# A change to a kernel

A Trainium2 kernel in raw Bass. Each change is traced through the code before it is run; then its result is given, and at the end why.

## The inputs

From the reference program:

~~~python
kernel_name = 'mk_rec_standalone_d1_rec_r8_24cf80'
~~~

The reference program's inputs, by name, type and shape:

~~~text
r_target_item: int32 [256, 2]
r_hist_item: int32 [256, 200, 2]
r_neg_hist_item: int32 [256, 200, 2]
r_hist_valid_lens: int32 [256]
r_sparse_feature: int32 [256, 8]
L0_rec_dense_feature: float32 [256, 16]
L0_rec_emb: float32 [12500, 32]
L0_rec_gru_wih: float32 [192, 64]
L0_rec_gru_whh: float32 [192, 64]
L0_rec_gru_bih: float32 [192]
L0_rec_gru_bhh: float32 [192]
L0_rec_augru_wih: float32 [192, 64]
L0_rec_augru_whh: float32 [192, 64]
L0_rec_augru_bih: float32 [192]
L0_rec_augru_bhh: float32 [192]
L0_rec_att_w1: float32 [256, 64]
L0_rec_att_b1: float32 [64]
L0_rec_att_w2: float32 [64, 16]
L0_rec_att_b2: float32 [16]
L0_rec_att_w3: float32 [16, 1]
L0_rec_att_b3: float32 [1]
L0_rec_bn_gamma: float32 [336]
L0_rec_bn_beta: float32 [336]
L0_rec_dnn_w1: float32 [336, 256]
L0_rec_dnn_b1: float32 [256]
L0_rec_dnn_w2: float32 [256, 128]
L0_rec_dnn_b2: float32 [128]
L0_rec_out_w: float32 [128, 1]
L0_rec_out_b: float32 [1]
~~~

## The kernel

This version passes the check below. Parts that the changes do not touch are left out, as marked.

~~~python
from contextlib import ExitStack
import concourse.bass as bass
from concourse import mybir
F32 = mybir.dt.float32
BF16 = mybir.dt.bfloat16
I32 = mybir.dt.int32
U32 = mybir.dt.uint32
ALU = mybir.AluOpType
ACT = mybir.ActivationFunctionType
AX = mybir.AxisListType
B, T, E, V = 256, 200, 32, 12500
D = 2 * E
HALF = D
P = 128
NSP = 8
ND = 16
# ... lines 17 to 20 left out
UN = 8
BODIES = T // UN
# ... lines 23 to 29 stand in the diff
               att_w3, att_b3, bn_par, w1, b1, w2, b2, out_w, out_b, out):
    ctx = ExitStack()
    with ctx:
        def sb(name, shape, dt=F32):
            return ctx.enter_context(nc.sbuf_tensor(name, shape, dt))
        def bank(name):
            return ctx.enter_context(nc.psum_tensor(name, [P, 512], F32))
        def sem(name):
            return ctx.enter_context(nc.semaphore(name))
# ... lines 39 to 45 left out
        def early(shape, dt=F32, rows_=P):
            n = 1
            for k in shape:
                n *= k
            words = n if dt != BF16 else n // 2
            flat = hist_a[:, :, :].rearrange("p k d -> p (k d)")[0:rows_, spare[0]:spare[0] + words]
            spare[0] += words
            assert spare[0] <= (UN + 1 + T) * D
            flat = flat if dt == F32 else flat.bitcast(dt)
            return flat if len(shape) == 1 else flat.rearrange("p (a b) -> p a b", a=shape[0])
# ... lines 56 to 70 left out
        above = early([B])
# ... lines 72 to 74 left out
        ends_i = sb("ends_i", [1, 2], I32)
        ends_f = sb("ends_f", [1, 2])
# ... lines 77 to 90 stand in the diff
        ab2 = sb("ab2", [P, 1])
        aw3 = sb("aw3", [P, 8])
# ... lines 93 to 106 left out
        att_bc = sb("att_bc", [P, 2 * UN, 2 * D])
        r_t = sb("r_t", [P, 2 * D])
        z_t = sb("z_t", [P, 2 * D])
        az_t = sb("az_t", [P, 2 * D])
        m_t = sb("m_t", [P, 2 * D])
        n_t = sb("n_t", [P, 2 * D])
        v_t = sb("v_t", [P, 2 * D])
        keep_t = sb("keep_t", [P, 2 * D])
        state = sb("state", [P, 2, 2 * D])
# ... lines 116 to 136 left out
        bank_r = [bank(f"bank_r{q}") for q in range(2)]
        bank_z = [bank(f"bank_z{q}") for q in range(2)]
        bank_n = [bank(f"bank_n{q}") for q in range(2)]
        turn_bank = [bank_r[1], bank_z[1]]
        bank_1 = bank("bank_1")
        bank_2 = bank("bank_2")
        att_dram = nc.dram_tensor("att_dram", [2, 2, 2 * T + UN, D], F32, kind="Internal").ap()
        s_ints = sem("s_ints")
        s_weights = sem("s_weights")
        s_dnn = sem("s_dnn")
        s_consts = sem("s_consts")
# ... lines 148 to 159 left out
        s_filed = sem("s_filed")
        s_permt = sem("s_permt")
        s_permc = sem("s_permc")
        s_query = sem("s_query")
# ... lines 164 to 169 stand in the diff
        s_l1 = [sem(f"s_l1_{c}") for c in range(2)]
        s_l1q = [sem(f"s_l1q_{c}") for c in range(2)]
# ... lines 172 to 182 left out
        s_hist = sem("s_hist")
        s_stored = sem("s_stored")
# ... lines 185 to 187 left out
        s_feat = sem("s_feat")
        s_dt = sem("s_dt")
# ... lines 190 to 215 left out
        alone = Steps("alone")
        aug_a = Steps("aug_a")
        gru_b = Steps("gru_b")
        both = Steps("both")
        def cols(tile, pair, off=0, u=0):
            if not pair:
                return tile[:, off + u % 2 * D:off + (u % 2 + 1) * D]
            four = tile[:, off:off + 4 * D].rearrange("p (k d) -> p k d", d=D)
            return four[:, 0:4:3, :] if u % 2 == 0 else four[:, 1:3, :]
        def chain_cols(c, off, u):
            at = off + (u % 2 if c == 0 else 1 - u % 2) * D
            return slice(at, at + D)
        def own(tile, pair):
            return tile[:, :].rearrange("p (c d) -> p c d", d=D) if pair else tile[:, 0:D]
        def blocks(tile, first, n):
            flat = tile[:, :, :].rearrange("p k d -> p (k d)")
            return flat[:, bass.ds(limited(first * D, 0, flat.shape[1] - n * D), n * D)]
        def b_slot(top, u):
            return top - 1 - u
        def pair_of_states(c, base, u):
            return blocks(hist_a, base + (UN + 1 + u), 2) if c == 0 else blocks(slot_x, b_slot(base, u + 1), 2)
        def pair_of_inputs(c, base, u):
            return blocks(slot_x, base + u, 2) if c == 0 else blocks(slot_x, b_slot(base, u + 1), 2)
# ... lines 239 to 251 left out
        def _(sp):
            sp.dma_start(lrow_i, lens_row).then_inc(s_ints, 16)
# ... lines 254 to 260 stand in the diff
            sp.dma_start(ab2[:, :], att_b2).then_inc(s_weights, 16)
            sp.dma_start(aw3[:, :], att_w3).then_inc(s_weights, 16)
            sp.dma_start(ab3[:, :], att_b3).then_inc(s_weights, 16)
# ... lines 264 to 308 left out
            at = held(sp, "first_at", (n_b & 1) * UN, 0, UN)
            load_att(1, 0, at, s_bc_both)
            with sp.Fori(0, n_rest) as i:
                first_a = held(sp, "next_a", (n_b + i + 1) * UN, UN, 2 * T)
                first_b = held(sp, "next_b", (i + 1) * UN, UN, T)
                at = held(sp, "next_at", ((n_b + i + 1) & 1) * UN, 0, UN)
                sp.wait_ge(both.az_ok, i * UN + 1)
                sp.wait_ge(s_bc, n_b * 32 + 32)
# ... lines 317 to 324 left out
        def _(pool):
            nc.gpsimd.memset(ident[:, :], 0.0).then_inc(s_consts, 1)
# ... lines 327 to 332 stand in the diff
                           allow_small_or_imprecise_dtypes=True).then_inc(s_consts, 1)
            nc.gpsimd.iota(pos_rank[:, 0:P], pattern=[[1, P]], base=0, channel_multiplier=0,
                           allow_small_or_imprecise_dtypes=True).then_inc(s_consts, 1)
            nc.gpsimd.iota(pos_rank[:, P:B], pattern=[[-1, P]], base=B - 1, channel_multiplier=0,
                           allow_small_or_imprecise_dtypes=True).then_inc(s_consts, 1)
            nc.gpsimd.iota(slot_no[:, :], pattern=[[1, T]], base=0, channel_multiplier=0,
                           allow_small_or_imprecise_dtypes=True).then_inc(s_consts, 1)
# ... lines 340 to 386 left out
        def _(pe):
            mm = nc.tensor.matmul
            pe.wait_ge(s_perm, 1)
            for c in range(2):
                for k in range(2):
                    last = mm(bank_r[c][:, 0:IDX + MISC], perm[:, k, c * P:(c + 1) * P],
# ... lines 393 to 395 left out
            for k in range(2):
                last = mm(bank_z[0][0:1, k * P:(k + 1) * P], ends[:, k:k + 1], ident[:, :], start=True, stop=True)
            last.then_inc(s_sorted, 1)
            for c in range(2):
                for k in range(2):
                    last = nc.tensor.transpose(bank_n[c][:, k * P:(k + 1) * P], perm[:, k, c * P:(c + 1) * P],
                                               ident[:, :])
            last.then_inc(s_permt, 1)
            pe.wait_ge(s_dnn, 128)
            for k in range(2):
                last = mm(bank_2[0:ND, 256:512], dense_sb[:, k, :], perm[:, k, :], start=k == 0, stop=k == 1)
            last.then_inc(s_dt, 1)
            def turn(m, k, q):
                pe.wait_ge(s_pair[2 * k + q], m * 64 + 64)
                if q == 0 and not (isinstance(m, int) and m == 0):
                    pe.wait_ge(s_filed, m * 8 + (4 * k - 3))
# ... lines 412 to 431 stand in the diff
                pe.wait_ge(s_qh[c], m)
                pe.wait_ge(s_a1[c], m)
                to = bank_1[:, 0:P]
                mm(to, aw1[:, 1, :], states, start=True, stop=False)
                mm(to, aw1[:, 3, :], qh[:, p % 2, :, :], start=False, stop=True).then_inc(s_l1[c], 1)
            def att_layer2(c, p, m):
                pe.wait_ge(s_a1[c], m + 1)
                mm(bank_2[:, 0:P], aw2[:, p, :], att1[:, :], start=p == 0, stop=p == 3,
                   skip_group_check=True).then_inc(s_l2[c], 1)
            def att_layer3(c, body1):
# ... lines 442 to 447 stand in the diff
                for q in range(2):
                    turn(0, k, q)
            pe.wait_ge(s_filed, 5)
            seed_rz(0, GRU, 0, pair_of_inputs(0, 0, 0))
            seed_n(0, GRU, 0, pair_of_inputs(0, 0, 0))
            pe.wait_ge(s_target, 64)
            nc.tensor.transpose(bank_1[:, 0:P], target[:, :, :].rearrange("p c d -> p (c d)"),
                                ident[:, :]).then_inc(s_query, 1)
            pe.wait_ge(s_qcopy, 4)
            pe.wait_ge(s_feat, 1)
            for c in range(2):
                last = mm(bank_2[:, c * D:(c + 1) * D], aw1[:, 0, :], query[c][:, :], start=True, stop=True)
            last.then_inc(s_hq, 1)
            pe.wait_ge(s_hqs, 2)
            n_slots, n_more = bounds(pe)
            n_b = pe.snap(n_more + 1)
            def phase1(i, turning):
# ... lines 465 to 473 stand in the diff
                        turn(i + 1, u // 4, u // 2 % 2)
                    if u == 2:
                        att_layer3(0, i + 1)
                    m = i * 4 + (u // 2 + 1)
                    if u % 2 == 0:
                        att_layer1(0, pair_behind(0, base, base - UN, u), (u // 2 - 1) % 4, m)
# ... lines 480 to 485 left out
                    if u % 2 == 0:
                        if u == 2:
                            pe.wait_ge(s_filed, i * 8 + 9)
# ... lines 489 to 503 left out
            def att_turn(c, bank_):
                pe.wait_ge(s_prob[c], 1)
                flat = prob[:, :, :].rearrange("p s t -> p (s t)")
                for k in range(4):
                    n = min(P, 2 * T - k * P)
# ... lines 509 to 533 stand in the diff
                    att_layer1(0, pair_of_states(0, T - UN, UN - 2), 3, BODIES * 4 + 1)
                if u == 1:
                    att_layer2(0, 3, BODIES * 4 + 1)
                if u == 2:
                    att_layer3(0, BODIES + 1)
                if u == 4:
# ... lines 540 to 546 stand in the diff
                    att_layer1(1, pair_behind(1, first_top, None, u - 1), u // 2 - 1, u // 2)
                if u == 4:
# ... lines 549 to 553 left out
            with pe.Fori(0, n_more) as j:
                i = pe.snap(limited(j + 1, 1, BODIES - 1))
                base, ba = pe.snap(j * UN + UN), pe.snap(j * UN)
                top = pe.snap(limited(n_slots * UN - base, UN, 2 * T))
                for u in range(UN):
                    chain_step(aug_a, 0, AUG, u, ba + (u + 1))
                    if u % 2 == 0:
                        chain_seed(gru_b, 1, GRU, base + u, pair_of_inputs(1, top, u))
                    else:
# ... lines 563 to 575 stand in the diff
            first = pe.snap(sp_min(pe, "first_pair", done, T - UN))
            for u in range(UN):
                chain_step(aug_a, 0, AUG, u, ba + (u + 1))
# ... lines 579 to 586 left out
                if u == 0:
                    pe.wait_ge(gru_b.state_ok, n_b * UN + 1)
# ... lines 589 to 598 left out
                if u % 2 and u < UN - 1:
                    chain_seed(aug_a, 0, AUG, ba + (u + 1), pair_of_states(0, ba, u + 1))
            n_rest = pe.snap(sp_max(pe, BODIES - n_b, n_b))
            with pe.Fori(0, n_rest) as i:
                base = pe.snap(sp_min(pe, "pair", (n_b + i) * UN, T - UN))
                begun = pe.snap(i * UN)
                top = pe.snap(limited(n_slots * UN - begun, UN, 2 * T))
# ... lines 606 to 612 stand in the diff
                    h = state[:, u % 2, :]
                    add_state(cols(bank_n[q], True, 4 * D, u), gw[:, 9 + N_, :], h).then_inc(both.n_mm, 1)
                    add_state(cols(bank_z[q], True, 0, u), gw[:, 9 + Z_, :], h).then_inc(both.z_mm, 1)
                    if u % 2 == 0:
                        seed_all(1 - q, AUG, 0, pair_of_states(0, base, u + 2))
# ... lines 618 to 621 left out
            for c in range(2):
                for k in range(2):
                    last = nc.tensor.transpose(bank_1[:, (2 * c + k) * P:(2 * c + k + 1) * P],
                                               sparse[:, c, k * P:(k + 1) * P], ident[:, :])
            last.then_inc(s_spt, 1)
            pe.wait_ge(s_norm, 1)
            for m in range(2):
                for k, rows_ in enumerate((P, P, D + ND)):
                    last = mm(bank_r[m][:, 0:B], w1_sb[0:rows_, k, m * P:(m + 1) * P], fnorm[k][0:rows_, :],
# ... lines 631 to 645 left out
        def _(act):
            A = nc.scalar.activation
            def file_piece(m, k, n):
# ... lines 649 to 652 left out
                dst = slot_x[s * D:(s + 1) * D, bass.ds(m * UN + (4 * k + e), 2, step=2), :]
                A(dst, src, ACT.Copy).then_inc(s_filed, 1)
            def sig_r(s, bank_, u, pair, t1):
                act.wait_ge(s.r_mm, t1)
                A(own(r_t, pair), cols(bank_, pair, 0, u), ACT.Sigmoid).then_inc(s.r_ok, 1)
            def sig_z(s, bank_, u, pair, t1):
                act.wait_ge(s.z_mm, t1)
                A(own(z_t, pair), cols(bank_, pair, 0, u), ACT.Sigmoid).then_inc(s.z_ok, 1)
            def tanh(s, bank_, u, pair, t1):
                act.wait_ge(s.pre_ok, t1)
                A(own(n_t, pair), cols(bank_, pair, 0, u), ACT.Tanh).then_inc(s.n_ok, 1)
            def att_relu1(c, m):
                act.wait_ge(s_l1q[c], m)
                act.wait_ge(s_l2[c], m)
                A(att1[:, :], bank_1[:, 0:P], ACT.Relu).then_inc(s_a1[c], 1)
            def att_relu2(c, seen):
                act.wait_ge(s_l2[c], seen)
# ... lines 670 to 676 stand in the diff
                last = A(perm_t[:, c, :], bank_n[c][:, 0:B], ACT.Copy)
            last.then_inc(s_permc, 1)
            act.wait_ge(s_dt, 1)
            A(feat[2][D:D + ND, :], bank_2[0:ND, 256:512], ACT.Copy).then_inc(s_feat, 1)
# ... lines 681 to 689 left out
            n_b = act.snap(n_more + 1)
            def phase1(i, turning):
                base = act.snap(i * UN) if not isinstance(i, int) else i * UN
# ... lines 693 to 715 left out
            def exps(c):
                act.wait_ge(s_max[c], 1)
                for s in range(2):
                    last = A(prob[:, s, :], score[c][:, s, UN:], ACT.Exp, bias=smx[:, s:s + 1],
                             accum_out=ssum[:, s:s + 1])
                last.then_inc(s_exp[c], 1)
# ... lines 722 to 735 stand in the diff
                    att_relu2(0, BODIES * 4 + 2)
                if u == 3:
# ... lines 738 to 740 left out
            with act.Fori(0, n_more) as j:
                i = act.snap(limited(j + 1, 1, BODIES - 1))
                base, ba = act.snap(j * UN + UN), act.snap(j * UN)
# ... lines 744 to 750 left out
            ba = act.snap(limited(n_more * UN, UN, T - UN))
# ... lines 752 to 766 left out
            A(std[:, :], mv[:, :, 1], ACT.Sqrt).then_inc(s_std, 1)
            act.wait_ge(s_h1, 1)
            for m in range(2):
                A(h1[:, m, :], bank_r[m][:, 0:B], ACT.Relu, bias=b1_sb[:, m:m + 1]).then_inc(s_h1c, 1)
            act.wait_ge(s_h2, 1)
            A(h2[:, :], bank_z[0][:, 0:B], ACT.Relu, bias=b2_sb[:, :]).then_inc(s_h2c, 1)
        @block.vector
        def _(dve):
            v = nc.vector
            count = [0]
            def link(ins):
                count[0] += 1
# ... lines 779 to 785 stand in the diff
            link(v.tensor_scalar(key_col[:, 0:1], iota_p[:, :], 0.0, None, ALU.add))
            link(v.tensor_scalar(key_col[:, 1:2], iota_p[:, :], float(P), None, ALU.add))
            link(v.scalar_tensor_tensor(key_col[:, :], lcol_i[:, :], float(B), key_col[:, :], ALU.mult, ALU.add))
# ... lines 789 to 795 left out
            at = IDX + MISC - 1
# ... lines 797 to 819 left out
            n_b = dve.snap(n_more + 1)
# ... lines 821 to 823 left out
            for f in range(2):
                link(v.tensor_tensor(rows[:, f, 0:T], srt[:, 0, 0:IDX].rearrange("p (k f) -> p f k", f=2)[:, f, :],
                                     from_b[:, 0:T, f], ALU.subtract))
                link(v.tensor_tensor(rows[:, f, 0:T], rows[:, f, 0:T], keep_a, ALU.mult))
                link(v.tensor_tensor(slot_idx[:, 0:T, f], rows[:, f, 0:T], from_b[:, 0:T, f], ALU.add))
            v.memset(slot_idx[:, 2 * T:, :], 0)
# ... lines 830 to 856 stand in the diff
            v.memset(hist_a[:, UN + 1 + T:, :], 0.0)
            v.memset(qh[:, :, :, :], 0.0)
            v.memset(att1[:, :], 0.0)
            v.memset(att2[:, :], 0.0)
# ... lines 861 to 867 stand in the diff
                v.memset(v_t[:, k:k + 1], 0.0).then_inc(free, 1)
            v.memset(z_t[:, :], 0.0).then_inc(s_setup, 1)
            dve.wait_ge(s_hq, 1)
            for c in range(2):
                v.tensor_scalar(hq[c][:, :], bank_2[:, c * D:(c + 1) * D], ab1[:, :], None,
                                ALU.add).then_inc(s_hqs, 1)
            def sums(s, bank_, u, pair, t1):
                dve.wait_ge(s.r_ok, t1)
                dve.wait_ge(s.n_mm, t1)
                v.tensor_tensor(own(m_t, pair), cols(bank_, pair, 4 * D, u), own(r_t, pair),
                                ALU.mult).then_inc(s.mul_ok, 1)
                dve.wait_ge(s.mul_ok, t1)
                v.tensor_tensor(cols(bank_, pair, 0, u), own(m_t, pair), cols(bank_, pair, 0, u),
                                ALU.add).then_inc(s.pre_ok, 1)
# ... lines 882 to 892 stand in the diff
                dve.wait_ge(both.z_ok, t1)
                a = blocks(att_bc, flip * (UN * 2) + 2 * u, 2)
# ... lines 895 to 927 stand in the diff
                                ALU.mult).then_inc(s_qh[c], 1)
            def att_add_query(c, m):
                twice = hq[c][:, :].rearrange("p (o d) -> p o d", o=1).to_broadcast([P, 2, D])
                to = bank_1[:, 0:P].rearrange("p (o d) -> p o d", o=2)
                dve.wait_ge(s_l1[c], m)
                v.tensor_tensor(to, to, twice, ALU.add).then_inc(s_l1q[c], 1)
            def file_scores(c, i, body1):
                dve.wait_ge(s_l3[c], body1)
                src = bank_2[:, P:P + 8].rearrange("p (g s) -> p s g", s=2)
                for e in range(2):
                    at = e if c == 0 else 1 - e
                    to = limited(i * UN + at, 0, T + at)
                    last = v.tensor_copy(score[c][:, :, bass.ds(to, 4, step=2)], src[e * D:(e + 1) * D])
                last.then_inc(s_sc[c], 1)
            def masks(c):
                for s in range(2):
                    last = v.tensor_scalar(mask[:, s, :], slot_no[0:D, 0:T], len_f[:, c, s:s + 1], None, ALU.is_lt)
# ... lines 945 to 952 left out
            def normalise(c):
                dve.wait_ge(s_exp[c], 1)
                link(v.reciprocal(ssum[:, :], ssum[:, :]))
                for s in range(2):
                    last = v.scalar_tensor_tensor(prob[:, s, :], prob[:, s, :], ssum[:, s:s + 1], mask[:, s, :],
                                                  ALU.mult, ALU.mult)
                last.then_inc(s_prob[c], 1)
            def copy_turned(c, bank_):
# ... lines 961 to 963 left out
                v.tensor_copy(prob_t[0:left, 3, :], bank_[0:left, 3 * D:4 * D]).then_inc(s_ptc[c], 1)
            masks(0)
            def phase1(i):
                base = dve.snap(i * UN) if not isinstance(i, int) else i * UN
                for u in range(UN):
                    t1 = base + (u + 1)
                    sums(alone, bank_n[u // 2 % 2], u, False, t1)
# ... lines 971 to 977 stand in the diff
                        dve.wait_ge(s_hist, base + (u + 2))
                        att_query(0, pair_behind(0, base, None, u + 1), u // 2)
# ... lines 980 to 987 left out
            v.memset(state[:, 0, D:2 * D], 0.0).then_inc(gru_b.state_ok, 1)
            v.memset(state[:, 0, 0:D], 0.0).then_inc(aug_a.state_ok, 1)
            first_top = limited(n_slots * UN, T + UN, 2 * T)
            for u in range(UN):
                def between():
                    if u % 2 == 0:
                        dve.wait_ge(s_stored, u + 2)
# ... lines 995 to 1001 stand in the diff
                    file_scores(0, BODIES, BODIES + 1)
                    score_max(0)
# ... lines 1004 to 1009 left out
            with dve.Fori(0, n_more) as j:
                i = dve.snap(limited(j + 1, 1, BODIES - 1))
                base, ba = dve.snap(j * UN + UN), dve.snap(j * UN)
                top = dve.snap(limited(n_slots * UN - base, UN, 2 * T))
                flip = dve.snap(j & 1)
                dve.wait_ge(s_bc, i * 32)
                for u in range(UN):
                    def between():
                        if u % 2 == 0:
                            dve.wait_ge(s_stored, base + (u + 2))
                            att_query(1, pair_behind(1, top, top + UN, u), (u // 2 - 1) % 4)
                        else:
# ... lines 1022 to 1035 stand in the diff
                if u == 1:
                    att_add_query(1, n_b * 4)
                if u == 3:
                    file_scores(1, n_b, n_b)
# ... lines 1040 to 1044 left out
            dve.wait_ge(aug_a.state_ok, n_b * UN + 1)
            dve.wait_ge(s_bc, n_b * 32 + 32)
            link(v.memset(state[:, 0, D:2 * D], 0.0))
            v.tensor_copy(v_t[:, :], state[:, 0, :]).then_inc(both.v_ok, 1)
            v.memset(keep_t[:, :], 0.0).then_inc(both.keep_ok, 1)
            v.memset(m_t[:, :], 0.0).then_inc(both.state_ok, 1)
            n_rest = dve.snap(sp_max(dve, BODIES - n_b, n_b))
            with dve.Fori(0, n_rest) as i:
                begun = dve.snap(i * UN)
                flip = dve.snap((n_b + i) & 1)
# ... lines 1055 to 1102 left out
def kernel(**inputs):
# ... lines 1104 to 1109 left out
    two = lambda a: np.ascontiguousarray(a.reshape(2, P, -1).transpose(1, 0, 2))
    ints = np.concatenate([hist.reshape(B, -1), x["r_target_item"], x["r_sparse_feature"], lens[:, None],
                           hist[:, ::-1].reshape(B, -1)], axis=1)
    gate_w, gate_b = [], []
# ... lines 1114 to 1129 left out
    three = lambda a: np.ascontiguousarray(pad(a[order]).reshape(3, P, -1).transpose(1, 0, 2))
    arrays = {
        "lens_row": np.broadcast_to(lens[None, :], (P, B)),
        "lens_col": lens.reshape(2, P).T,
        "ints": two(ints),
# ... lines 1135 to 1141 stand in the diff
        "att_b2": np.concatenate([x["L0_rec_att_b2"]] * 8)[:, None],
        "att_w3": aw3,
        "att_b3": np.broadcast_to(x["L0_rec_att_b3"][None, :], (D, 1)),
        "bn_par": three(np.stack([x["L0_rec_bn_gamma"], x["L0_rec_bn_beta"]], axis=1)),
# ... lines 1146 to 1160 left out
~~~

## The check

Each version is built for the chip and then run in the instruction-level simulator with its race detector on. The run must end, and the outputs must be finite and agree with the reference within bounds. A version can fail by a data race, a semaphore race, a deadlock, NaN or inf, wrong values, a read of memory that it has not written, or a refusal by the build. The simulator fills memory that was never written with NaN and refuses most reads of bytes that still belong to an earlier tile.

## Change 1, to the kernel above

~~~diff
--- before.py
+++ after.py
@@ -23,7 +23,7 @@
 SLOTS = 2 * T
 MISC = 2 + NSP + 1
 IDX = 2 * T
-WARM = 2
+WARM = 1
 R_, Z_, N_ = 0, 1, 2
 GRU, AUG = 0, 1
 def build_dien(nc, lens_row, lens_col, ints, dense, emb, gate_w, gate_b, att_w1, att_b1, att_w2, att_b2,
@@ -77,14 +77,14 @@
         table_call = sb("table_call", [P, 1])
         past_stage = sb("past_stage", [P, 1])
         ident = sb("ident", [P, P])
-        ones_b = sb("ones_b", [P, P], BF16)
         gw = sb("gw", [P, 12, P])
-        minus_r = sb("minus_r", [P, P])
-        gb = early([12, P], rows_=3)
-        gbs = early([8, P], rows_=3)
-        gbr = early([8, P], rows_=3)
-        gb1 = early([8, P], BF16, rows_=3)
-        bias_w = sb("bias_w", [P, 8, P], BF16)
+        minus_r = sb("minus_r", [P, 2, P])
+        gb_col = sb("gb_col", [P, 12])
+        bias_col = sb("bias_col", [P, 8])
+        parts = early([3, 8])
+        part_b = early([8], BF16)
+        bias_t = sb("bias_t", [P, P], BF16)
+        pick = sb("pick", [P, 8, P], BF16)
         aw1 = sb("aw1", [P, 4, P])
         ab1 = sb("ab1", [P, 1])
         aw2 = sb("aw2", [P, 4, P])
@@ -164,6 +164,8 @@
         s_qcopy = sem("s_qcopy")
         s_hq = sem("s_hq")
         s_hqs = sem("s_hqs")
+        s_parts = sem("s_parts")
+        s_bt = sem("s_bt")
         s_setup = sem("s_setup")
         s_ztail = sem("s_ztail")
         s_qh = [sem(f"s_qh{c}") for c in range(2)]
@@ -254,7 +256,7 @@
             sp.dma_start(lcol_i[:, :], lens_col).then_inc(s_ints, 16)
             sp.dma_start(raw[:, :, :], ints).then_inc(s_ints, 16)
             sp.dma_start(gw[:, :, :], gate_w).then_inc(s_weights, 16)
-            sp.dma_start(gb[:, :, :], gate_b).then_inc(s_weights, 16)
+            sp.dma_start(gb_col[:, :], gate_b).then_inc(s_weights, 16)
             sp.dma_start(aw1[:, :, :], att_w1).then_inc(s_weights, 16)
             sp.dma_start(ab1[:, :], att_b1).then_inc(s_weights, 16)
             sp.dma_start(aw2[:, :, :], att_w2).then_inc(s_weights, 16)
@@ -327,6 +329,13 @@
             pool.wait_ge(s_consts, 1)
             nc.gpsimd.affine_select(out=ident[:, :], in_=ident[:, :], compare_op=ALU.not_equal, fill=1.0, base=0,
                                     pattern=[[-1, P]], channel_multiplier=1).then_inc(s_consts, 1)
+            nc.gpsimd.memset(pick[:, :, :], 0.0).then_inc(s_consts, 1)
+            pool.wait_ge(s_consts, 3)
+            for k in range(3):
+                nc.gpsimd.affine_select(out=pick[:, :, :], in_=pick[:, :, :], compare_op=ALU.not_equal, fill=1.0,
+                                        base=-8 * k, pattern=[[-1, 8], [0, P]],
+                                        channel_multiplier=1).then_inc(s_consts, 1)
+                pool.wait_ge(s_consts, 4 + k)
             nc.gpsimd.iota(iota_b, pattern=[[1, B]], base=0, channel_multiplier=0,
                            allow_small_or_imprecise_dtypes=True).then_inc(s_consts, 1)
             nc.gpsimd.iota(iota_p[:, :], pattern=[[1, 1]], base=0, channel_multiplier=1,
@@ -412,20 +421,25 @@
                 pair = fetched[:, 4 * k + 2 * q:4 * k + 2 * q + 2, :].rearrange("p k d -> p (k d)")
                 done = nc.tensor.transpose(turn_bank[k][:, P * q:P * (q + 1)], pair, ident[:, :])
                 done.then_inc(s_turned, 1)
+            def add_bias(dst, at, first, n):
+                mm(dst, bias_t[0:24, :], pick[0:24, first:first + n, :], start=at == 0, stop=True,
+                   skip_group_check=True)
             def seed(to, at, bias, w, x):
-                mm(to[:, at:at + P], bias_w[:, bias, :], ones_b[:, :], start=at == 0, stop=w is None,
-                   skip_group_check=True)
-                if w is not None:
-                    mm(to[:, at:at + P], gw[:, w, :], x, start=False, stop=True, skip_group_check=True)
+                add_bias(to[:, at:at + P], at, bias, 1)
+                mm(to[:, at:at + P], gw[:, w, :], x, start=False, stop=True, skip_group_check=True)
             def seed_rz(q, kind, at, x):
                 seed(bank_r[q], at, 4 * kind + R_, 6 * kind + R_, x)
                 seed(bank_z[q], at, 4 * kind + Z_, 6 * kind + Z_, x)
             def seed_n(q, kind, at, x):
-                seed(bank_n[q], at, 4 * kind + 2, 6 * kind + N_, x)
-                seed(bank_n[q], 4 * D + at, 4 * kind + 3, None, None)
+                two = bank_n[q][:, :].rearrange("p (o n) -> p o n", o=2)[:, :, at:at + P]
+                add_bias(two, at, 4 * kind + 2, 2)
+                mm(bank_n[q][:, at:at + P], gw[:, 6 * kind + N_, :], x, start=False, stop=True,
+                   skip_group_check=True)
             def seed_all(q, kind, at, x):
                 seed_rz(q, kind, at, x)
                 seed_n(q, kind, at, x)
+            def seed_plain(to, kind, g, x):
+                mm(to[:, 0:P], gw[:, 6 * kind + g, :], x, start=True, stop=True, skip_group_check=True)
             def add_state(dst, w, h):
                 return mm(dst, w, h, start=False, stop=True, skip_group_check=True)
             def att_layer1(c, states, p, m):
@@ -442,6 +456,13 @@
                 pe.wait_ge(s_a2[c], body1)
                 mm(bank_2[:, P:P + 8], att2[:, :], aw3[:, :], start=True, stop=True,
                    skip_group_check=True).then_inc(s_l3[c], 1)
+            def keep_clock(bank_, n):
+                for _ in range(n):
+                    mm(bank_[:, 0:2 * P], ident[:, :], gw[:, 0:2, :], start=True, stop=True, skip_group_check=True)
+            pe.wait_ge(s_parts, 1)
+            pe.wait_ge(s_feat, 1)
+            nc.tensor.transpose(bank_2[0:24, 0:P], parts.rearrange("p k g -> p (k g)"), ident[:, :]).then_inc(s_bt, 1)
+            keep_clock(bank_1, 8)
             pe.wait_ge(s_setup, 1)
             pe.wait_ge(s_permc, 1)
             for k in range(2):
@@ -465,9 +486,12 @@
                 base = pe.snap(i * UN) if not isinstance(i, int) else i * UN
                 for u in range(UN):
                     q, t1 = u // 2 % 2, base + (u + 1)
+                    pe.wait_ge(alone.keep_ok, t1)
+                    add_state(cols(bank_r[0], False, 0, u), minus_r[:, GRU, :], keep_t[:, 0:D])
+                    pe.wait_ge(alone.v_ok, t1)
+                    add_state(cols(bank_r[0], False, 0, u), gw[:, 3 + R_, :], v_t[:, 0:D]).then_inc(alone.r_mm, 1)
                     pe.wait_ge(alone.state_ok, t1)
                     h = state[:, u % 2, 0:D]
-                    add_state(cols(bank_r[0], False, 0, u), gw[:, 3 + R_, :], h).then_inc(alone.r_mm, 1)
                     add_state(cols(bank_n[q], False, 4 * D, u), gw[:, 3 + N_, :], h).then_inc(alone.n_mm, 1)
                     add_state(cols(bank_z[0], False, 0, u), gw[:, 3 + Z_, :], h).then_inc(alone.z_mm, 1)
                     if turning and u % 2:
@@ -509,25 +533,29 @@
                     last = nc.tensor.transpose(bank_[0:n, k * D:(k + 1) * D], flat[:, k * P:k * P + n],
                                                ident[0:D, 0:D])
                 last.then_inc(s_pt[c], 1)
-            def keep_clock(bank_, n):
-                w = bias_w[:, 0:4, :].rearrange("p g c -> p (g c)")
-                for _ in range(n):
-                    mm(bank_[:, :], ones_b[:, :], w, start=True, stop=True, skip_group_check=True)
             def chain_step(s, c, kind, u, t1):
                 pe.wait_ge(s.state_ok, t1)
                 h = state[:, u % 2, c * D:(c + 1) * D]
                 for to, off, g, done in ((bank_r, 0, R_, s.r_mm), (bank_n, 4 * D, N_, s.n_mm), (bank_z, 0, Z_, s.z_mm)):
                     add_state(to[c][:, chain_cols(c, off, u)], gw[:, 6 * kind + 3 + g, :], h).then_inc(done, 1)
             def chain_seed(s, c, kind, t1, x):
+                chain_seed_rz(s, c, kind, t1, x)
+                chain_seed_n(s, c, kind, t1, x)
+            def chain_seed_rz(s, c, kind, t1, x):
                 pe.wait_ge(s.r_ok, t1)
                 pe.wait_ge(s.z_ok, t1)
-                seed_rz(c, kind, 0, x)
+                seed_plain(bank_r[c], kind, R_, x)
+                seed_plain(bank_z[c], kind, Z_, x)
+            def chain_seed_n(s, c, kind, t1, x):
                 pe.wait_ge(s.n_ok, t1)
-                seed_n(c, kind, 0, x)
+                seed_plain(bank_n[c], kind, N_, x)
+            def chain_first(c, kind, x):
+                for g, to in ((R_, bank_r), (Z_, bank_z), (N_, bank_n)):
+                    seed_plain(to[c], kind, g, x)
             keep_clock(bank_n[0], WARM)
             pe.wait_ge(s_filed, n_slots * 8 + 1)
             first_top = limited(n_slots * UN, T + UN, 2 * T)
-            seed_all(1, GRU, 0, pair_of_inputs(1, first_top, 0))
+            chain_first(1, GRU, pair_of_inputs(1, first_top, 0))
             for u in range(UN):
                 chain_step(gru_b, 1, GRU, u, u + 1)
                 if u == 0:
@@ -540,7 +568,7 @@
                     att_turn(0, bank_r[0])
                 if u == 6:
                     pe.wait_ge(s_ptc[0], 1)
-                    seed_all(0, AUG, 0, pair_of_states(0, 0, 0))
+                    chain_first(0, AUG, pair_of_states(0, 0, 0))
                 if u < 6:
                     keep_clock(bank_n[0], WARM)
                 if u % 2 and u > 1:
@@ -563,13 +591,14 @@
                         if u == 3:
                             att_layer3(1, i)
                         att_layer1(1, pair_behind(1, top, top + UN, u - 1), (u // 2 - 1) % 4, i * 4 + u // 2)
+                        chain_seed_rz(aug_a, 0, AUG, ba + (u + 1), pair_of_states(0, ba, u + 1))
                     chain_step(gru_b, 1, GRU, u, base + (u + 1))
                     if u % 2 == 0:
                         if u == 4:
                             pe.wait_ge(s_sc[1], i)
                         att_layer2(1, (u // 2 - 2) % 4, j * 4 + (u // 2 + 3))
                     else:
-                        chain_seed(aug_a, 0, AUG, ba + (u + 1), pair_of_states(0, ba, u + 1))
+                        chain_seed_n(aug_a, 0, AUG, ba + (u + 1), pair_of_states(0, ba, u + 1))
             ba = pe.snap(limited(n_more * UN, UN, T - UN))
             done = pe.snap(limited(n_b * UN, UN, T))
             last_top = pe.snap(limited(n_slots * UN - ba, UN, 2 * T))
@@ -606,7 +635,7 @@
                 for u in range(UN):
                     q, t1 = 1 - u // 2 % 2, begun + (u + 1)
                     pe.wait_ge(both.keep_ok, t1)
-                    add_state(cols(bank_r[q], True, 0, u), minus_r[:, :], keep_t[:, :])
+                    add_state(cols(bank_r[q], True, 0, u), minus_r[:, AUG, :], keep_t[:, :])
                     pe.wait_ge(both.v_ok, t1)
                     add_state(cols(bank_r[q], True, 0, u), gw[:, 9 + R_, :], v_t[:, :]).then_inc(both.r_mm, 1)
                     pe.wait_ge(both.state_ok, t1)
@@ -670,7 +699,7 @@
                 A(att2[:, :], bank_2[:, 0:P], ACT.Relu, bias=ab2[:, :]).then_inc(s_a2[c], 1)
             def load_gate_functions():
                 A(table_call[:, :], iota_p[:, :], ACT.Sigmoid)
-            act.wait_ge(s_consts, 7)
+            act.wait_ge(s_consts, 11)
             load_gate_functions()
             act.wait_ge(s_permt, 1)
             for c in range(2):
@@ -722,14 +751,16 @@
                 load_gate_functions()
             def chain_step(s, c, u, t1, between=None):
                 mine, at = slice(c * D, (c + 1) * D), chain_cols(c, 0, u)
+                kind = AUG if c == 0 else GRU
+                r_bias, z_bias, n_bias = (bias_col[:, 4 * kind + g:4 * kind + g + 1] for g in range(3))
                 act.wait_ge(s.r_mm, t1)
-                A(r_t[:, mine], bank_r[c][:, at], ACT.Sigmoid).then_inc(s.r_ok, 1)
+                A(r_t[:, mine], bank_r[c][:, at], ACT.Sigmoid, bias=r_bias).then_inc(s.r_ok, 1)
                 if between:
                     between()
                 act.wait_ge(s.z_mm, t1)
-                A(z_t[:, mine], bank_z[c][:, at], ACT.Sigmoid).then_inc(s.z_ok, 1)
+                A(z_t[:, mine], bank_z[c][:, at], ACT.Sigmoid, bias=z_bias).then_inc(s.z_ok, 1)
                 act.wait_ge(s.pre_ok, t1)
-                A(n_t[:, mine], bank_n[c][:, at], ACT.Tanh).then_inc(s.n_ok, 1)
+                A(n_t[:, mine], bank_n[c][:, at], ACT.Tanh, bias=n_bias).then_inc(s.n_ok, 1)
             for u in range(UN):
                 chain_step(gru_b, 1, u, u + 1, (lambda: att_relu1(0, BODIES * 4 + 1)) if u == 1 else None)
                 if u == 1:
@@ -779,7 +810,7 @@
                 ins.then_inc(s_dve, 1)
                 dve.wait_ge(s_dve, count[0])
             dve.wait_ge(s_ints, 48)
-            dve.wait_ge(s_consts, 7)
+            dve.wait_ge(s_consts, 11)
             link(v.tensor_scalar(lrow_i, lrow_i, 0.0, float(T), ALU.max, ALU.min))
             link(v.tensor_scalar(lcol_i[:, :], lcol_i[:, :], 0.0, float(T), ALU.max, ALU.min))
             link(v.scalar_tensor_tensor(key_row, lrow_i, float(B), iota_b, ALU.mult, ALU.add))
@@ -830,27 +861,26 @@
             v.tensor_copy(slot_idx[:, T:2 * T, :].rearrange("p k f -> p (k f)"),
                           from_b[:, T:, :].rearrange("p k f -> p (k f)")).then_inc(s_table, 1)
             dve.wait_ge(s_weights, 128)
-            v.memset(bias_w[:, :, :].rearrange("p g c -> p (g c)").bitcast(F32), 0.0)
-            v.memset(ones_b[:, :], 1.0)
+            v.tensor_scalar(gw[:, Z_, :], gw[:, Z_, :], -1.0, None, ALU.mult)
+            v.tensor_scalar(gw[:, 3 + Z_, :], gw[:, 3 + Z_, :], -1.0, None, ALU.mult)
             for k in range(2):
-                link(v.tensor_tensor(gbs[:, 4 * k:4 * k + 2, :], gb[:, 6 * k:6 * k + 2, :],
-                                     gb[:, 6 * k + 3:6 * k + 5, :], ALU.add))
-                link(v.tensor_copy(gbs[:, 4 * k + 2:4 * k + 3, :], gb[:, 6 * k + 2:6 * k + 3, :]))
-                link(v.tensor_copy(gbs[:, 4 * k + 3:4 * k + 4, :], gb[:, 6 * k + 5:6 * k + 6, :]))
-            link(v.tensor_scalar(gbs[:, Z_, :], gbs[:, Z_, :], -1.0, None, ALU.mult))
-            link(v.tensor_scalar(gw[:, Z_, :], gw[:, Z_, :], -1.0, None, ALU.mult))
-            link(v.tensor_scalar(gw[:, 3 + Z_, :], gw[:, 3 + Z_, :], -1.0, None, ALU.mult))
-            link(v.tensor_scalar(minus_r[:, :], gw[:, 9 + R_, :], -1.0, None, ALU.mult))
-            link(v.tensor_copy(gb1[:, :, :], gbs[:, :, :]))
-            link(v.tensor_scalar(bias_w[0:3, :, :], gb1[:, :, :], ident[0:3, 0:1], None, ALU.mult))
-            link(v.tensor_tensor(gbr[:, :, :], gbs[:, :, :], gb1[:, :, :], ALU.subtract))
-            link(v.tensor_copy(gb1[:, :, :], gbr[:, :, :]))
-            flat_b = bias_w[0:3, :, :].rearrange("p g c -> p (g c)")
-            flat_1 = gb1[:, :, :].rearrange("p g c -> p (g c)")
-            link(v.scalar_tensor_tensor(flat_b, flat_1, ident[0:3, 1:2], flat_b, ALU.mult, ALU.add))
-            link(v.tensor_tensor(gbs[:, :, :], gbr[:, :, :], gb1[:, :, :], ALU.subtract))
-            link(v.tensor_copy(gb1[:, :, :], gbs[:, :, :]))
-            link(v.scalar_tensor_tensor(flat_b, flat_1, ident[0:3, 2:3], flat_b, ALU.mult, ALU.add))
+                v.tensor_scalar(minus_r[:, k, :], gw[:, 6 * k + 3 + R_, :], -1.0, None, ALU.mult)
+                v.tensor_tensor(bias_col[:, 4 * k:4 * k + 2], gb_col[:, 6 * k:6 * k + 2],
+                                gb_col[:, 6 * k + 3:6 * k + 5], ALU.add)
+                v.tensor_copy(bias_col[:, 4 * k + 2:4 * k + 3], gb_col[:, 6 * k + 2:6 * k + 3])
+                last = v.tensor_copy(bias_col[:, 4 * k + 3:4 * k + 4], gb_col[:, 6 * k + 5:6 * k + 6])
+            link(last)
+            link(v.tensor_scalar(bias_col[:, Z_:Z_ + 1], bias_col[:, Z_:Z_ + 1], -1.0, None, ALU.mult))
+            link(v.tensor_copy(part_b, bias_col[:, :]))
+            link(v.tensor_copy(parts[:, 0, :], part_b))
+            link(v.tensor_tensor(parts[:, 2, :], bias_col[:, :], parts[:, 0, :], ALU.subtract))
+            link(v.tensor_copy(part_b, parts[:, 2, :]))
+            link(v.tensor_copy(parts[:, 1, :], part_b))
+            link(v.tensor_tensor(parts[:, 2, :], parts[:, 2, :], parts[:, 1, :], ALU.subtract))
+            link(v.tensor_copy(part_b, parts[:, 2, :]))
+            v.tensor_copy(parts[:, 2, :], part_b).then_inc(s_parts, 1)
+            dve.wait_ge(s_bt, 1)
+            v.tensor_copy(bias_t[0:24, :], bank_2[0:24, 0:P])
             v.tensor_tensor(aw1[:, 1, :], aw1[:, 1, :], aw1[:, 2, :], ALU.subtract)
             v.tensor_tensor(aw1[:, 0, :], aw1[:, 0, :], aw1[:, 2, :], ALU.add)
             v.memset(hist_a[:, 0:UN + 1, :], 0.0)
@@ -861,7 +891,9 @@
             v.memset(feat[2][0:D, :], 0.0)
             v.memset(mv[:, :, :], 0.0)
             v.memset(state[:, 0, :], 0.0)
-            first_counts = [s_filed, s_hist, s_stored, s_stored, alone.state_ok, s_qh[0]]
+            v.memset(keep_t[:, :], 0.0)
+            link(v.memset(v_t[:, :], 0.0))
+            first_counts = [s_filed, s_hist, s_stored, s_stored, alone.state_ok, alone.v_ok, alone.keep_ok, s_qh[0]]
             for c in range(2):
                 first_counts += [s_a1[c], s_l2[c]]
             for k, free in enumerate(first_counts):
@@ -882,11 +914,11 @@
             def kept(s, n, w, before, t1):
                 return v.scalar_tensor_tensor(keep_t[:, 0:n], w[:, 0:n], -1.0, before, ALU.add,
                                               ALU.mult).then_inc(s.keep_ok, 1)
-            def new_state(s, n, w, after, t1, lead):
+            def new_state(s, n, w, after, t1):
                 dve.wait_ge(s.n_ok, t1)
                 v.tensor_tensor(v_t[:, 0:n], w[:, 0:n], n_t[:, 0:n], ALU.mult).then_inc(s.v_ok, 1)
-                dve.wait_ge(s.v_ok, t1 + lead)
-                dve.wait_ge(s.keep_ok, t1 + lead)
+                dve.wait_ge(s.v_ok, t1 + 1)
+                dve.wait_ge(s.keep_ok, t1 + 1)
                 v.tensor_tensor(after, v_t[:, 0:n], keep_t[:, 0:n], ALU.subtract).then_inc(s.state_ok, 1)
             def both_step(u, flip, t1):
                 sums(both, bank_n[1 - u // 2 % 2], u, True, t1)
@@ -895,33 +927,54 @@
                 v.tensor_tensor(az_t[:, :], z_t[:, :], a, ALU.mult).then_inc(both.az_ok, 1)
                 dve.wait_ge(both.az_ok, t1)
                 kept(both, 2 * D, az_t, state[:, u % 2, :], t1)
-                new_state(both, 2 * D, az_t, state[:, (u + 1) % 2, :], t1, 1)
-            def chain_step(s, c, u, t1, flip=None, between=None):
-                mine, w = slice(c * D, (c + 1) * D), (az_t, z_t)[c]
-                before, after = state[:, u % 2, mine], state[:, (u + 1) % 2, mine]
+                new_state(both, 2 * D, az_t, state[:, (u + 1) % 2, :], t1)
+            steps_of, weight = (aug_a, gru_b), (az_t, z_t)
+            def mine(c):
+                return slice(c * D, (c + 1) * D)
+            def op_mul(c, u, t1):
+                s, b = steps_of[c], 4 * (AUG, GRU)[c] + 3
+                dve.wait_ge(s.r_ok, t1)
+                dve.wait_ge(s.n_mm, t1)
+                v.scalar_tensor_tensor(m_t[:, mine(c)], bank_n[c][:, chain_cols(c, 4 * D, u)],
+                                       bias_col[:, b:b + 1], r_t[:, mine(c)], ALU.add, ALU.mult).then_inc(s.mul_ok, 1)
+            def op_pre(c, u, t1):
+                s, to = steps_of[c], bank_n[c][:, chain_cols(c, 0, u)]
+                dve.wait_ge(s.mul_ok, t1)
+                v.tensor_tensor(to, m_t[:, mine(c)], to, ALU.add).then_inc(s.pre_ok, 1)
+            def op_weigh(u, t1, flip):
+                dve.wait_ge(aug_a.z_ok, t1)
+                v.tensor_tensor(az_t[:, mine(0)], z_t[:, mine(0)], blocks(att_bc, flip * (UN * 2) + 2 * u, 1),
+                                ALU.mult).then_inc(aug_a.az_ok, 1)
+            def op_keep(c, u, t1):
+                s = steps_of[c]
+                dve.wait_ge(aug_a.az_ok if c == 0 else gru_b.z_ok, t1)
+                v.scalar_tensor_tensor(keep_t[:, mine(c)], weight[c][:, mine(c)], -1.0, state[:, u % 2, mine(c)],
+                                       ALU.add, ALU.mult).then_inc(s.keep_ok, 1)
+            def op_new(c, u, t1):
+                s = steps_of[c]
+                dve.wait_ge(s.n_ok, t1)
+                if c == 0:
+                    dve.wait_ge(s.az_ok, t1)
+                v.tensor_tensor(v_t[:, mine(c)], weight[c][:, mine(c)], n_t[:, mine(c)], ALU.mult).then_inc(s.v_ok, 1)
+            def op_state(c, u, t1):
+                s = steps_of[c]
                 if c == 1:
                     dve.wait_ge(s_stored, t1)
-                dve.wait_ge(s.r_ok, t1)
-                dve.wait_ge(s.n_mm, t1)
-                v.tensor_tensor(m_t[:, mine], bank_n[c][:, chain_cols(c, 4 * D, u)], r_t[:, mine],
-                                ALU.mult).then_inc(s.mul_ok, 1)
-                dve.wait_ge(s.mul_ok, t1)
-                to = bank_n[c][:, chain_cols(c, 0, u)]
-                v.tensor_tensor(to, m_t[:, mine], to, ALU.add).then_inc(s.pre_ok, 1)
-                dve.wait_ge(s.z_ok, t1)
+                dve.wait_ge(s.v_ok, t1)
+                dve.wait_ge(s.keep_ok, t1)
+                v.tensor_tensor(state[:, (u + 1) % 2, mine(c)], v_t[:, mine(c)], keep_t[:, mine(c)],
+                                ALU.subtract).then_inc(s.state_ok, 1)
+            def chain_step(c, u, t1, flip=None, between=None, whole=True):
+                op_mul(c, u, t1)
+                op_pre(c, u, t1)
                 if c == 0:
-                    v.tensor_tensor(az_t[:, mine], z_t[:, mine], blocks(att_bc, flip * (UN * 2) + 2 * u, 1),
-                                    ALU.mult).then_inc(s.az_ok, 1)
-                    dve.wait_ge(s.az_ok, t1)
-                v.scalar_tensor_tensor(keep_t[:, mine], w[:, mine], -1.0, before, ALU.add,
-                                       ALU.mult).then_inc(s.keep_ok, 1)
+                    op_weigh(u, t1, flip)
+                op_keep(c, u, t1)
                 if between:
                     between()
-                dve.wait_ge(s.n_ok, t1)
-                v.tensor_tensor(v_t[:, mine], w[:, mine], n_t[:, mine], ALU.mult).then_inc(s.v_ok, 1)
-                dve.wait_ge(s.v_ok, t1)
-                dve.wait_ge(s.keep_ok, t1)
-                v.tensor_tensor(after, v_t[:, mine], keep_t[:, mine], ALU.subtract).then_inc(s.state_ok, 1)
+                if whole:
+                    op_new(c, u, t1)
+                    op_state(c, u, t1)
             def att_query(c, states, p):
                 twice = query[c][:, :].rearrange("p (o d) -> p o d", o=1).to_broadcast([P, 2, D])
                 v.tensor_tensor(qh[:, p % 2, :, :], twice, states.rearrange("p (o d) -> p o d", o=2),
@@ -971,7 +1024,7 @@
                     dve.wait_ge(alone.z_ok, t1)
                     kept(alone, D, z_t, state[:, u % 2, 0:D], t1)
                     after = state[:, (u + 1) % 2, 0:D]
-                    new_state(alone, D, z_t, after, t1, 0)
+                    new_state(alone, D, z_t, after, t1)
                     dve.wait_ge(alone.state_ok, t1 + 1)
                     v.tensor_copy(blocks(hist_a, base + (UN + 1 + u), 1), after).then_inc(s_hist, 1)
                     if u % 2:
@@ -995,7 +1048,7 @@
                         att_query(1, pair_behind(1, first_top, None, u), u // 2 - 1)
                     else:
                         att_add_query(1, u // 2)
-                chain_step(gru_b, 1, u, u + 1, None, between if u > 1 else None)
+                chain_step(1, u, u + 1, None, between if u > 1 else None, u < UN - 1)
                 if u == 0:
                     att_add_query(0, BODIES * 4 + 1)
                 if u == 2:
@@ -1022,14 +1075,27 @@
                             if u == 3:
                                 file_scores(1, i, i)
                             att_add_query(1, i * 4 + u // 2)
-                    chain_step(aug_a, 0, u, ba + (u + 1), flip)
-                    chain_step(gru_b, 1, u, base + (u + 1), None, between)
+                    ta, tb = ba + (u + 1), base + (u + 1)
+                    op_mul(0, u, ta)
+                    op_new(1, u - 1, base + u)
+                    op_pre(0, u, ta)
+                    op_state(1, u - 1, base + u)
+                    op_weigh(u, ta, flip)
+                    op_mul(1, u, tb)
+                    op_keep(0, u, ta)
+                    op_new(0, u, ta)
+                    op_pre(1, u, tb)
+                    op_state(0, u, ta)
+                    between()
+                    op_keep(1, u, tb)
+            op_new(1, UN - 1, n_b * UN)
+            op_state(1, UN - 1, n_b * UN)
             ba = dve.snap(limited(n_more * UN, UN, T - UN))
             last_top = dve.snap(limited(n_slots * UN - ba, UN, 2 * T))
             flip = dve.snap(n_more & 1)
             dve.wait_ge(s_bc, n_b * 32)
             for u in range(UN):
-                chain_step(aug_a, 0, u, ba + (u + 1), flip)
+                chain_step(0, u, ba + (u + 1), flip)
                 if u == 0:
                     dve.wait_ge(s_stored, n_b * UN + 2)
                     att_query(1, pair_of_states(1, last_top, UN - 2), 3)
@@ -1135,7 +1201,7 @@
         "dense": two(x["L0_rec_dense_feature"]),
         "emb": x["L0_rec_emb"],
         "gate_w": np.stack(gate_w, axis=1),
-        "gate_b": np.stack([np.stack(gate_b)] * 3),
+        "gate_b": np.stack(gate_b, axis=1),
         "att_w1": np.stack([_twice(w1[k * D:(k + 1) * D]) for k in range(4)], axis=1),
         "att_b1": np.concatenate([x["L0_rec_att_b1"]] * 2)[:, None],
         "att_w2": aw2,
~~~

### Trace

1. Hunks in order.
- `WARM` 2 to 1.
- `ones_b`, `bias_w`, `gb*` go; `minus_r` becomes [P,2,P]; new `gb_col`, `bias_col`, `bias_t`, `pick`; `parts`, `part_b` alias `hist_a`.
- New semaphores `s_parts`, `s_bt`.
- SP loads `gb_col`.
- Pool builds `pick`: four more `s_consts` increments.
- PE: `add_bias`, two-block `seed_n`, `seed_plain`.
- PE: `keep_clock` moves; transpose of `parts` into `bank_2[0:24, 0:P]`; 8 warm matmuls into `bank_1`.
- PE phase1: the r term comes from `keep_t` and `v_t`.
- PE chain seeds become plain; rz and n split.
- `minus_r[:, AUG, :]`.
- ACT: `s_consts` 11; gate biases from `bias_col`.
- DVE: `s_consts` 11; new bias setup; priming of `alone.v_ok`, `alone.keep_ok`.
- DVE: chain split into `op_*` and interleaved.
- Host: `gate_b` is [128,12].

2. `s_consts`. `ident` gives 1, 2; the `pick` memset 3; three selects 4 to 6, each waited. Five iotas give 7 to 11, matching both waits of 11. The select tests p − 8k − g, so `pick[p,g,:]` is 1 for p = g, g+8, g+16. After the transpose, row 8k+g of `bias_t` holds part k of bias g, so `add_bias` sums three parts. Shapes agree.

3. DVE setup, same-engine neighbours. `minus_r` reads `gw` slices 3 and 9; the unlinked negations write slices 1 and 4. These are disjoint. `link(last)` precedes the first read of `bias_col`. Each step of the split into `parts` but the last is linked; the last raises `s_parts`. Is `part_b` rewritten while read? Its reader `tensor_copy(parts[:, 0, :], part_b)` is linked before the rewrite. Closed.

4. `bank_2` transpose. PE waits `s_parts` 1 and `s_feat` 1, so ACT has finished reading `bank_2[0:ND, 256:512]`. DVE reads after `dve.wait_ge(s_bt, 1)`. PE next writes `bank_2` (hq) after `pe.wait_ge(s_setup, 1)`, which DVE raises later. `v.memset(hist_a[:, 0:UN + 1, :], 0.0)` also follows `s_bt`, so `parts` is consumed first. `s_feat` depends on `s_permt` and `s_dt`, both issued earlier on PE: no cycle.

5. `keep_clock(bank_1, 8)` reads `gw[:, 0:2, :]`, including slice 1 negated by DVE. That write precedes the linked chain ending in `s_parts`, which PE waits. `bank_1` is next written by PE itself. The later printed calls write `bank_n[0][:, 0:256]`, with `start=True`.

6. Priming. `link(v.memset(v_t[:, :], 0.0))` precedes the eight-plus memsets `v_t[:, k:k + 1]`, closing that write-after-write. The `keep_t` memset precedes the same link. Both semaphores start at 1, so PE's waits at t1=1 pass, and `new_state` waits t1+1 = 2 at the first step and 201 at the last.

7. Phase1 values. r = −W·keep + W·v = W·(v − keep), the state. Does DVE overwrite `keep_t` or `v_t` while PE reads them? `kept` at t1 follows `sums`, which waits `r_ok` t1, behind `r_mm` t1, attached to the second matmul. The Trainium skill, "TensorE: Matmul & The Clock Gate", states that matmuls complete in program order. Closed. Dropping the `state_ok` wait ahead of the `bank_r[0]` write: ACT's read at t1−1 precedes `n_ok` t1−1, hence `v_ok` t1, but `keep_ok` t1 follows `sums`' `r_ok` wait too. Closed. The `bank_r` seeding in phase1 (lines 480 to 503) is left out.

8. Written bits of `bank_n[c]` columns 256:384. `seed_plain` writes only 0:128 with `start=True`. The Trainium skill, "PSUM — Partial Sum Buffer", states this clears the bits of the whole bank, and a later unflagged matmul overwrites where the bit is clear. The two steps after a seed use `chain_cols(c, 4*D, u)` at 256 and 320, one each, so each overwrites. `op_mul` then adds bias `4*kind+3` before the product with r, and ACT adds bias `4*kind+2` inside Tanh. For `aug_a`, `chain_first` at u=6 follows the last `keep_clock` (u<6). The values hold.

9. `chain_seed_rz(aug_a, ...)` moved ahead of the `gru_b` step at odd u. It waits `r_ok`, `z_ok` at ba+u+1; the readers of `bank_r[0]`, `bank_z[0]` are ACT only. ACT's loop is left out; with A before B, `z_ok` needs `z_mm`, already issued. `chain_seed_n` waits `n_ok`, behind `pre_ok`, behind `op_mul`. Closed.

10. Interleaved DVE loop, trip j=0, u=0: ta=1, tb=9, `base + u`=8.
- `op_mul(0)` waits `aug_a.r_ok` 1. PE needs `aug_a.state_ok` 1 (memset); ACT has finished B step 8, needing `pre_ok` 8, issued in the prologue.
- `op_new(1,-1,8)`, `op_state(1,-1,8)` write `state[:, 0, 64:128]`; `state_ok` becomes 9, which PE's step tb=9 waits.
- PE `chain_seed(gru_b, ..., 8)` needs `n_ok` 8 from ACT: met.
- `op_mul(1,0,9)` needs ACT's `r_ok` 9; ACT first finishes A's Tanh, needing `op_pre(0)`, issued earlier. No cycle.
- Odd u: PE issues `att_layer3(1,i)` and `att_layer1` before the B step. `att_layer1` waits `s_qh`, raised by `between()` at u−1: earlier. `att_add_query` now comes after `op_mul(1,u)`, as in the old order. `file_scores` still precedes PE's `s_sc` wait at u=4.
- Last trip: tb = n_b·8; the tail `op_new`/`op_state` at `n_b * UN` gives `state_ok` n_b·8+1, the value PE waits. One increment per step on every semaphore remains.

11. The moved `s_stored` wait. It now sits in `op_state(1)`, which writes the state slot read by the store of an earlier step. Same value t1, directly before the write. `between()` at even u waits `s_stored` base+u+2. With two primed counts this needs the store of the state after step base+u, written by `op_state(1,u-1)` earlier in this trip. The storing code is left out.

12. Cross-engine write-after-read with the delayed B ops. ACT rewrites `z_t[mine(1)]` at step t+1 after `z_mm` t+1, behind `state_ok` t+1, behind `op_state` t, which waited `v_ok` and `keep_ok` t. `n_t` likewise. `op_keep(1,u,tb)` reads state written by `op_state(1,u-1)`; it waits `z_ok` tb, which follows that `state_ok` through PE and ACT. `op_weigh` rewrites `az_t` after `z_ok` ta, behind `op_state(0)` of the prior step.

13. PSUM bank pairs. DVE on `bank_n[1]` (`op_mul`, `op_pre` tb) against PE: `n_mm` is waited, and the next PE write waits `state_ok` or `n_ok`. The same holds for `bank_n[0]`. `op_mul` has one PSUM tensor input and an SBUF pointer scalar starting in the same quadrant as `r_t`: legal.

14. Space. Added per partition: `pick` 2048 B, `minus_r` +512, `bias_t` 256, columns 80; removed 2048 and 256. Net about 600 B. The total cannot be formed from the printed lines.

15. Weighing. No printed line gives a certain fault. The residual risks are possible only: the unlinked DVE setup writes, which rely on a later link; the strided two-block output of `add_bias`, which stays inside one bank; and the left-out ACT loop and tail lines 1004 to 1009 and 1040 to 1044. The riskiest new access is the overwrite into `bank_n[c]` columns 256:384, closed by `start=True` in `seed_plain` with one write per column range per seed. The forecast is a pass.

Verdict before the run: it passes the check (chance of passing: 66 in 100).

### Result

The version passed the check.

## Why change 1 passed

A near version failed with a data race:

~~~text
PsumBankConflict: PSUM bank conflict (core 0): PE WRITE(bank_2) and the earlier Activation READ(bank_2) both use PSUM bank 7, partitions 0-31, and nothing orders them: the earlier instruction is Activation instruction #4 and engine PE is only synchronized with Activation instructions through #0.
Prior Instruction I-1937 : ACT Activation wait:S[s_dt]>=1 out=[dt.float32@feat2_set+16384:[[256, 16], [1, 256]]] in=[dt.float32@bank_2_set+256:[[512, 16], [1, 256]], 0, 1, 0] func=ActivationFunctionType.Copy  update:S[s_feat]++1
[cut]
~~~

From that version to this one:

~~~diff
--- before.py
+++ after.py
@@ -461,4 +461,5 @@
                     mm(bank_[:, 0:2 * P], ident[:, :], gw[:, 0:2, :], start=True, stop=True, skip_group_check=True)
             pe.wait_ge(s_parts, 1)
+            pe.wait_ge(s_feat, 1)
             nc.tensor.transpose(bank_2[0:24, 0:P], parts.rearrange("p k g -> p (k g)"), ident[:, :]).then_inc(s_bt, 1)
             keep_clock(bank_1, 8)
~~~

The tightest spot is the new transpose of `parts` into `bank_2[0:24, 0:P]`. ACT still uses that bank for `A(feat[2][D:D + ND, :], bank_2[0:ND, 256:512], ACT.Copy).then_inc(s_feat, 1)`. The columns are disjoint (0:128 against 256:512), but both accesses lie in partitions 0-31 of one bank.

The rule comes from the message and from the Trainium skill, "PSUM — Partial Sum Buffer": two engines on one bank and 32-partition quadrant collide even at disjoint columns, so the guard goes by bank and quadrant, not by address.

`pe.wait_ge(s_parts, 1)` orders PE behind DVE's bias split, not behind the ACT copy. `pe.wait_ge(s_feat, 1)` orders it behind the ACT copy, which carries the increment itself. The near version lacks that wait. Its message names I-1937, a read of `bank_2_set+256` with 16 partitions and 256 columns that updates `s_feat`, against a PE write of `bank_2`. The message is cut before it names the write, but the transpose is the only PE write to `bank_2` between the added wait and the existing `pe.wait_ge(s_feat, 1)` ahead of the query matmul.

In the earlier kernel the next printed PE write to `bank_2` was the `aw1[:, 0, :]` query matmul, which already stood behind a wait on `s_feat`. The transpose comes ahead of that wait and needs its own. DVE's read of `bank_2[0:24, 0:P]` inherits the order through `s_bt`. On a chip: not run.

The trace in hindsight. Step 4 decided it by closing the transpose with `s_feat`; step 15 ranked the `bank_n` overwrite above it.

Step 9's "the readers of `bank_r[0]`, `bank_z[0]` are ACT only" is too wide: `att_turn(0, bank_r[0])` fills that bank for DVE's `copy_turned` (call left out, so likely), closed by `pe.wait_ge(s_ptc[0], 1)`.

The recounts agree: `s_consts` 2+4+5 = 11, net space 592 B, `gru_b.state_ok` 9 after step 8.

Steps 7, 9, 10 and 11 rested on left-out lines: phase1 seeding, ACT's loop and the store behind `s_stored`. The pass settles those, the unlinked DVE writes and the two-block `add_bias` output for the simulator only.

To carry over. When a change adds a matmul or transpose into a PSUM bank already in use, list every earlier ACT or DVE access to that bank and quadrant, disjoint columns included. Check that a wait that orders the new write behind that access stands before the new write, not only before a later one.
